# A change to a kernel

A Trainium2 kernel in raw Bass. Each change is traced through the code before it is run; then its result is given, and at the end why.

## The inputs

The reference program's inputs, by name, type and shape:

~~~text
x: float32 [6250, 256]
src: int32 [100000]
dst: int32 [100000]
edge_weight: float32 [100000]
L0_gnn_W_src: float32 [256, 256]
L0_gnn_gamma: float32 [256]
L0_gnn_beta: float32 [256]
L0_ffn_W1: float32 [256, 1024]
L0_ffn_b1: float32 [1024]
L0_ffn_Wg: float32 [1024, 8]
L0_ffn_bg: float32 [8]
L0_ffn_Wd: float32 [8, 1024, 256]
L0_ffn_bd: float32 [8, 256]
L1_gnn_W: float32 [256, 256]
L1_gnn_b: float32 [256]
L1_gnn_W1: float32 [256, 256]
L1_gnn_b1: float32 [256]
L1_gnn_W2: float32 [256, 256]
L1_gnn_b2: float32 [256]
L1_ffn_Wg: float32 [256, 8]
L1_ffn_bg: float32 [8]
L1_ffn_bias: float32 [8]
L1_ffn_W1: float32 [8, 256, 512]
L1_ffn_b1: float32 [8, 512]
L1_ffn_W2: float32 [8, 512, 256]
L1_ffn_b2: float32 [8, 256]
~~~

## The kernel

This version passes the check below. Parts that the changes do not touch are left out, as marked.

~~~python
import numpy as np
import concourse.bass as bass
from concourse import mybir
from concourse.bass import IndirectOffsetOnAxis, ds
F32 = mybir.dt.float32
I32 = mybir.dt.int32
U16 = mybir.dt.uint16
U32 = mybir.dt.uint32
BF16 = mybir.dt.bfloat16
ALU = mybir.AluOpType
ACT = mybir.ActivationFunctionType
AX = mybir.AxisListType
ENG = mybir.EngineType
P = 128
N = 6250
D = 256
T = -(-N // P)
LAST = N - (T - 1) * P
KD = D // P
NE = 100000
CH = -(-NE // P)
EC = CH
EL = NE - (P - 1) * EC
ITEMS = CH + T - 1
IJ = -(-ITEMS // P)
AW = D + 1
# ... lines 27 to 35 left out
GC = 5
# ... lines 37 to 43 left out
HOTS = 8
# ... lines 45 to 47 left out
RING = 12
NCB = 3
G7 = 7
G2 = 2
PER_TILE = -(-ITEMS // T)
MARGIN = 10
STEP = 3
HEADS = -(-T // G2)
# ... lines 56 to 68 left out
def build(nc, x, src, dst, edge_weight, g0_w, g0_gamma, g0_beta, f0_w1, f0_b1, f0_wg, f0_bg, f0_wd,
# ... lines 70 to 72 left out
    sem = nc.alloc_semaphore
    vs = Steps(nc, v, "vector_step_done")
    sort_steps = Steps(nc, v, "sort_step_done")
    def view(reg, off, n, dt=F32, parts=P):
        size = 2 if dt in (BF16, U16) else 4
        v32 = reg[0:parts, off // 4:(off + n * size) // 4]
        return v32 if dt == F32 else v32.bitcast(dt)
    def small(name, n, dt=F32):
        return nc.alloc_sbuf_tensor(name, [P, n], dt)
# ... lines 82 to 85 left out
    X = nc.alloc_sbuf_tensor("x_rows", [P, T, D], F32)
# ... lines 87 to 89 left out
    R = nc.alloc_sbuf_tensor("ring_or_weights", [P, 4096], F32)
    rec_space = nc.alloc_sbuf_tensor("edge_records_by_src", [P, 3 * EC], F32)[:, :]
# ... lines 92 to 94 left out
    dloc = small("item_local_node", IJ * P)
    gidx = small("item_other_node", IJ * P, I32)
    wt = small("item_weight", IJ * P)
    iota = small("iota_row", P)
# ... lines 99 to 119 left out
    bank = [nc.alloc_psum_tensor(f"bank{k}", [P, 512], F32) for k in range(8)]
# ... lines 121 to 141 left out
    acc = view(C, 0, T * AW).rearrange("p (t a) -> p t a", a=AW)
    tail = 4 * T * AW
    kt1 = view(C, tail, EC, BF16)
    mask_e = view(C, tail + 1600, EC, BF16)
    ones_e = view(C, tail + 3200, EC, BF16)
    vals = view(C, tail + 3200, HC * PIECES, BF16).rearrange("p (e n) -> p e n", n=PIECES)
    scan_e = view(C, tail + 6144, EC)
    pos_e = view(C, tail + 9280, EC)
    lo_hot = view(C, tail + 12416, 2 * P).rearrange("p (n c) -> p n c", c=P)
    lo_tmp = view(C, tail + 13440, P)
    neg_lo = view(R, 4 * RING * AW, EC)
    kt1f = view(posr, 0, EC)
    idx1 = view(posr, 0, EC, I32)
    count_scratch = [mask_e, scan_e.bitcast(BF16)[:, 0:EC]]
    runs = view(R, 0, IJ * P * REC).rearrange("p (j e r) -> p j e r", j=IJ, r=REC)
    tb = view(R, 4 * IJ * P * REC, IJ)
    find_at = 4 * IJ * P * REC + 4 * IJ
    find_tmp = view(R, find_at, IJ * T).rearrange("p (j t) -> p j t", t=T)
    find_o = find_at + 4 * IJ * T
    i_first, i_int, i_end, kcount, i_shift = [view(R, find_o + 196 * n, T, I32 if n == 1 else F32) for n in range(5)]
    find_o += 196 * 5
# ... lines 163 to 170 stand in the diff
    row_hot = space(8192, 2 * GC * P, BF16).rearrange("p (b c k) -> p b c k", b=2, c=GC)
    lane_hot = space(10752, GC * LO, BF16).rearrange("p (c k) -> p c k", c=GC)
    spread = space(11392, 2 * GC * PIECES * LO, BF16).rearrange("p (b c n k) -> p b c n k", b=2, c=GC, n=PIECES)
    tile_hot = space(19072, 2 * HOTS * T).rearrange("p (b c t) -> p b c t", b=2, c=HOTS)
    hot_high = space(24576, ECP * HIGH, BF16).rearrange("p (e h) -> p e h", h=HIGH)
    hot_low = space(35584, ECP * LOW, BF16).rearrange("p (e l) -> p e l", l=LOW)
    low_of = space(48128, EC, BF16)
    same_col = view(R, 13312, P)
    row_digits = view(R, 13824, COLS)
    row_digit = view(R, 14272, HIGH)
    own_col = view(R, 14336, P)
    col_sums = view(R, 14848, LOW)
    by_digit = view(R, 14880, HIGH * LOW)
    def by_tile(off):
        return space(off, T * TG)
    own, total, first_at, first_row, rows = [by_tile(22208 + 3332 * n) for n in range(5)]
    whole = space(38868, T * TG, I32)
    rows_g, hit = space(38868, NGRP * T), space(38868, NGRP * T)
# ... lines 189 to 199 left out
    runs2 = view(R, 0, IJ * P * 2).rearrange("p (j e r) -> p j e r", j=IJ, r=2)
    local_int = space(0, IJ * P, I32)
    w0 = view(rec_space, 4 * (2 * EC + NGRP), KD * D).rearrange("p (k n) -> p k n", k=KD)
# ... lines 203 to 206 left out
    w1a = view(R, 0, KD * HID0).rearrange("p (k n) -> p k n", k=KD)
    row_t = view(C, tail + 12416, 2 * D).rearrange("p (n a) -> p n a", n=2)
    wd = view(C, 0, E0 * KH0 * D)
    logits = view(dloc, 0, T * 8).rearrange("p (t e) -> p t e", e=8)
    probs = view(dloc, 4 * T * 8, T * 8).rearrange("p (t e) -> p t e", e=8)
    best = view(gidx[:, :].bitcast(F32), 0, T * 8).rearrange("p (t e) -> p t e", e=8)
    best_at = gidx[:, T * 8:2 * T * 8].rearrange("p (t e) -> p t e", e=8)
    chosen = view(wt, 0, 2 * T)
    r_mask = view(wt, 8 * T, 2 * T)
    r_scan = view(wt, 16 * T, 2 * T)
    r_pos = view(wt, 24 * T, 2 * T)
    r_ones = view(wt, 32 * T, 2 * T)
    r_cnt = view(wt, 40 * T, 8)
    r_off = view(wt, 40 * T + 32, 8)
    r_int = view(wt, 40 * T + 64, 8, I32)
    r_tiles = view(wt, 40 * T + 96, 8)
    r_end = view(wt, 40 * T + 128, 8)
    r_row = view(wt, 40 * T + 160, SLOTS1)
    from_row = view(wt, 40 * T + 160 + 4 * SLOTS1, SLOTS1, I32)
    gate_row = view(dloc, 64 * T, SLOTS1, I32)
    to_row = view(wt, 40 * T + 160 + 8 * SLOTS1, SLOTS1, I32)
# ... lines 228 to 231 left out
    xt = space(4096, 2 * D).rearrange("p (n d) -> p n d", d=D)
    hr = space(6144, 3 * HID0).rearrange("p (n h) -> p n h", h=HID0)
    ht = space(18432, 2 * HID0).rearrange("p (n h) -> p n h", h=HID0)
    b1b = space(26624, HID0)
    wg0 = space(30720, KH0 * 8).rearrange("p (k e) -> p k e", e=8)
    bg0 = space(30720 + 256, 8)
    bd = view(R, 8192, E0 * D)
    red = view(wt, 0, T)
    NG = 4
    hg = space(0, NG * HID0).rearrange("p (n h) -> p n h", h=HID0)
    ys = space(30720, 4 * D).rearrange("p (n d) -> p n d", d=D)
    dm = view(wt, 0, T)
    gcn_w = [view(rec_space, 2048 * n, KD * D).rearrange("p (k n) -> p k n", k=KD) for n in range(3)]
    b2_b = view(rec_space, 6144, D)
    wg1 = view(rec_space, 7168, KD * 8).rearrange("p (k e) -> p k e", e=8)
    bg1 = view(rec_space, 7232, 8)
    bias1 = view(rec_space, 7264, 8)
    def pair(n):
# ... lines 250 to 255 stand in the diff
    best_at1 = space(45056, T * 8, I32).rearrange("p (t e) -> p t e", e=8)
    pairs = [(a, min(G2, T - a)) for a in range(0, T, G2)]
    GROUPS = T // G7
    w1e = view(C, 0, E1 * KD * HID1)
    w2e = view(C, 4 * E1 * KD * HID1, E1 * KH1 * D)
    b1e = view(R, 0, E1 * HID1)
    b2e = view(rec_space, 0, E1 * D)
    gate_t = space(41984, P, F32, 2 * T)
    NX = 5
    xg = space(0, NX * D).rearrange("p (n d) -> p n d", d=D)
    xt3 = space(5120, 3 * D).rearrange("p (n d) -> p n d", d=D)
    h1 = space(8192, 2 * HID1).rearrange("p (n h) -> p n h", h=HID1)
    h1t = space(12288, 2 * HID1).rearrange("p (n h) -> p n h", h=HID1)
    ys1 = space(16384, 4 * D).rearrange("p (n d) -> p n d", d=D)
    NGATE = RING - NX
    slot_gate = space(20480, NGATE).rearrange("p (n o) -> p n o", o=1)
    pads_set, x_padded, consts_begun, consts_made = sem("pads_set"), sem("x_padded"), sem("consts_begun"), sem("consts_made")
    dst_loaded, next_loaded, src_loaded, w_loaded = [sem(f"edge_{k}_loaded") for k in ("dst", "next", "src", "weight")]
    records_made, ready0, fall_known = sem("records_made"), sem("positions_begun"), sem("fall_known")
    counted, ends_summed = sem("counted"), sem("ends_summed")
    fall_summed, placed0, ordered0 = sem("fall_summed"), sem("placed0"), sem("sort_scatters")
    records_copied = sem("records_copied")
    bn_made, bn_used, var_ready, rooted = sem("bn_stats_made"), sem("bn_stats_used"), sem("variance_ready"), sem("rooted")
    shift_ready, applied_v, applied_s = sem("shift_ready"), sem("normed_by_vector"), sem("normed_by_scalar")
    table_written = sem("table_written")
    cf_ready, cf_turned = sem("item_tiles"), sem("item_tiles_turned")
# ... lines 282 to 288 stand in the diff
    lo_done, hi_done, deg_done, neg_lo_made, lo_abs = sem("lo_done"), sem("hi_done"), sem("deg_done"), sem("neg_lo_made"), sem("lo_abs")
    agg1_ready, placed1, first_done = sem("ones_columns_set"), sem("placed1"), sem("first_layer_summed")
    zeroed, ends_out, hots_in = sem("items_zeroed"), sem("ends_out"), sem("hots_set")
    spread_made, spread_summed, rows_merged, rows_stored = [sem(f"spread_{n}") for n in ("made", "summed", "merged", "stored")]
    records_in, normed_again = sem("item_records_loaded"), sem("normed_again")
    edge_scattered = [sem(f"edge_scatters{k}") for k in range(4)]
    w_in, f0_in = sem("gnn0_weights_loaded"), sem("ffn0_weights_loaded")
    rows_turned, turned_copied, prod_made, prod_out, rst_made, pilot_summed = [sem(n) for n in (
        "rows_turned", "rows_copied", "product_made", "product_out", "rst_made", "pilot_summed")]
    centered, squared, var_summed = sem("centered"), sem("squared"), sem("var_summed")
    bn_var, bn_root, wd_in, bn_applied = sem("bn_var"), sem("bn_root"), sem("experts0_loaded"), sem("bn_applied")
    x_in, x_tr, xt_in, h_made, biased, gelud, h_tr, ht_s, ht_v, lg_mm, lg_out = [sem(f"ffn0_{n}") for n in (
        "normed", "x_turned", "x_copied", "h_made", "biased", "gelu", "h_turned", "ht_by_scalar", "ht_by_vector",
        "logits_made", "logits_out")]
    hid_stored = [sem(f"hidden_stored{k}") for k in range(3)]
    sm_in, sm_exp = sem("softmax_shifted"), sem("softmax_exp")
    r_counted, r_summed, r_ready, r_lo, r_hi, r_hi_g, r_used, routed = [sem(f"route_{n}") for n in (
# ... lines 306 to 312 left out
    (scaled, a_tr, a_in, b_mm, b_in, c_mm, c_in, x_mm, x_out, applied2, g_tr, g_in, g_mm, g_out, best_done) = [
        sem(f"head_{n}") for n in ("scaled", "sums_turned", "sums_in", "b_made", "b_in", "c_made", "c_in", "x_made",
                                   "x_out", "normed", "n_turned", "n_in", "gate_made", "gate_out", "best_done")]
# ... lines 316 to 342 left out
    def begin_scalar():
        for k, (a, b) in enumerate(X_PARTS):
            s.dma_start(X[:, a:b, :], x[a * P:b * P, :].rearrange("(t p) d -> p t d", p=P)).then_inc(hid_stored[k], 16)
        s.wait_ge(x_padded, 1)
        s.dma_start(X[0:LAST, T - 1, :], x[(T - 1) * P:N, :]).then_inc(hid_stored[2], 16)
    def make_records_scalar():
# ... lines 349 to 352 left out
        s.activation(rec0[:, :, 0], raw_dst, ACT.Copy)
        s.activation(rec0[:, :, 1], raw_src, ACT.Copy).then_inc(records_made, 1)
        s.activation(rec1[:, :, 1], raw_w, ACT.Copy).then_inc(records_made, 1)
    def digits_vector():
# ... lines 357 to 362 left out
        v.tensor_tensor(hot_high[:, 0:EC, :],
                        iota[:, 0:HIGH * LOW].rearrange("p (h l) -> p h l", l=LOW)[:, :, 0].unsqueeze(1).broadcast_to([P, EC, HIGH]),
                        high_of.unsqueeze(2).broadcast_to([P, EC, HIGH]), ALU.is_equal)
        v.tensor_tensor(hot_low[:, 0:EC, :], iota[:, 0:LOW].unsqueeze(1).broadcast_to([P, EC, LOW]),
                        low_of.unsqueeze(2).broadcast_to([P, EC, LOW]), ALU.is_equal).then_inc(counted, 1)
# ... lines 368 to 374 left out
    def keep_own_columns():
        vs.then(v.tensor_reduce(row_digit[0:COLS], row_digits[0:COLS].rearrange("p (c h) -> p h c", h=HIGH), AX.X, ALU.add))
        v.wait_ge(ends_summed, 1)
        vs.then(v.tensor_tensor(own_col[0:COLS], bank[4][0:COLS, 0:P], same_col[0:COLS], ALU.mult))
        vs.then(v.tensor_reduce(col_sums[0:COLS], own_col[0:COLS].rearrange("p (c l) -> p l c", l=LOW), AX.X, ALU.add))
        v.tensor_tensor(by_digit[0:COLS].rearrange("p (h l) -> p h l", l=LOW),
                        row_digit[0:COLS].unsqueeze(2).broadcast_to([COLS, HIGH, LOW]),
                        col_sums[0:COLS].unsqueeze(1).broadcast_to([COLS, HIGH, LOW]), ALU.mult).then_inc(counted, 1)
# ... lines 383 to 390 left out
    def place_by_dst(t):
        sort_steps.then(v.tensor_scalar(mask_e, kt0, float(t), None, ALU.is_equal))
        sort_steps.then(v.tensor_tensor_scan(scan_e, ones_e, mask_e, offs[:, t:t + 1], ALU.mult, ALU.add))
        sort_steps.then(v.copy_predicated(pos_e, mask_e.bitcast(U16), scan_e))
    def begin_vector():
# ... lines 396 to 399 left out
        v.memset(X[:, T - 1, :], 0.0).then_inc(x_padded, 1)
# ... lines 401 to 405 left out
        v.memset(view(C, raw_end, (4 * T * AW - raw_end) // 4), 0.0).then_inc(consts_begun, 1)
    def order_vector():
        v.wait_ge(next_loaded, EDGES)
        vs.then(v.tensor_tensor(falls, raw_dst, raw_next, ALU.is_gt))
        v.tensor_reduce(small_f[:, :], falls, AX.X, ALU.max).then_inc(fall_known, 1)
# ... lines 411 to 417 left out
        with v.If(is_unordered > 0):
            for t in range(T):
                sort_steps.then(v.tensor_scalar(mask_e, kt0, float(t), None, ALU.is_equal, ALU.add, accum_out=offs[:, t:t + 1]))
# ... lines 421 to 434 left out
    def begin_gpsimd():
        g.iota(iota[:, :], pattern=[[1, P]], base=0, channel_multiplier=0, allow_small_or_imprecise_dtypes=True)
        g.iota(row_id[:, :], pattern=[[P, 2 * T]], base=1, channel_multiplier=1, allow_small_or_imprecise_dtypes=True)
# ... lines 438 to 452 left out
        g.iota(pos_e, pattern=[[1, EC]], base=NE - EL, channel_multiplier=0,
# ... lines 454 to 470 left out
    def norm_stats(a, b):
        at = {}
        for t in range(a, b + 1):
            if t < b:
                if bn["n"] >= 4:
                    v.wait_ge(bn_used, bn["n"] - 3)
                v.bn_stats(stats[:, bn["n"] % 4, :], X[:, t, :]).then_inc(bn_made, 1)
                at[t] = bn["n"]
                bn["n"] += 1
            if t > a:
                v.wait_ge(bn_made, at[t - 1] + 1)
                v.bn_aggr(mv[:, t - 1, :], stats[:, at[t - 1] % 4, :]).then_inc(bn_used, 1)
# ... lines 483 to 497 left out
    def norm_apply(t, to):
        return v.tensor_scalar(to, X[:, t, :], mv[:, t, 0:1], rstd[:, t:t + 1], ALU.subtract, ALU.mult)
# ... lines 500 to 509 left out
    def norm_tiles_scalar(k, to, group0, before):
        for n in range(GROUPS + 1):
# ... lines 512 to 514 left out
            if n:
                a = (n - 1) * G7
                s.wait_ge(shift_ready, k * GROUPS + n)
                for t in range(a + 1, a + G7):
                    s.activation(to[:, t, 0:D], X[:, t, :], ACT.Identity, bias=shift[:, t:t + 1],
# ... lines 520 to 528 left out
    def find_items_vector(k):
# ... lines 530 to 541 left out
        else:
            vs.then(v.tensor_copy(i_end, incl[:, :]))
            vs.then(v.tensor_scalar(i_int.bitcast(F32), iota[:, 0:T], float(PER_TILE), float(PER_TILE + MARGIN),
                                    ALU.mult, ALU.add))
            vs.then(v.tensor_tensor(i_int.bitcast(F32), i_end, i_int.bitcast(F32), ALU.is_gt))
            v.tensor_reduce(late[:, :], i_int.bitcast(F32), AX.X, ALU.max).then_inc(late_known, 1)
            v.wait_ge(late_known, 1)
        vs.then(v.tensor_tensor(find_tmp, i_end.unsqueeze(1).broadcast_to([P, IJ, T]),
                                item_plus_one.unsqueeze(2).broadcast_to([P, IJ, T]), ALU.is_lt))
        vs.then(v.tensor_reduce(ti, find_tmp, AX.X, ALU.add))
        if k == 0:
            vs.then(v.tensor_tensor(find_tmp, iota[:, 0:T].unsqueeze(1).broadcast_to([P, IJ, T]),
                                    ti.unsqueeze(2).broadcast_to([P, IJ, T]), ALU.is_equal))
            vs.then(v.tensor_tensor(find_tmp, find_tmp, i_shift.unsqueeze(1).broadcast_to([P, IJ, T]), ALU.mult))
            vs.then(v.tensor_reduce(cf, find_tmp, AX.X, ALU.add))
# ... lines 557 to 560 left out
        v.tensor_scalar(cf, ti, float(T - 1), float(AW), ALU.min, ALU.mult).then_inc(cf_ready, 1)
# ... lines 562 to 566 left out
    def gather_runs():
        g.wait_ge(runs_known, 1)
        by_run = rec_d.rearrange("(c e) r -> c (e r)", e=P)
        for j in range(IJ):
            g.indirect_dma_start(view(R, j * P * REC * 4, P * REC), None, by_run,
                                 IndirectOffsetOnAxis(ap=ci[:, j:j + 1], axis=0)).then_inc(runs_in, 16)
    FIELDS = (1, 0)
    def take_items_vector():
        v.wait_ge(runs_in, 16 * IJ)
        v.tensor_tensor(runs[:, :, :, 0], runs[:, :, :, 0], tb.unsqueeze(2).broadcast_to([P, IJ, P]),
                        ALU.subtract).then_inc(local_made, 1)
        for n, f in enumerate(FIELDS):
            v.wait_ge(turned, n + 1)
            for j in range(0, IJ, 4):
                cols = slice(j * P, min(IJ, j + 4) * P)
                read = bank[4 + 2 * n + j // 4][:, 0:cols.stop - cols.start]
                if f == 0:
                    v.tensor_copy(dloc[:, cols], read).then_inc(fields_out_v, 1)
                else:
                    v.tensor_scalar(gidx[:, cols], read, float(T * P - 1), None, ALU.min).then_inc(fields_out_v, 1)
# ... lines 587 to 595 left out
    def load_records_sync():
        rec = item_d[0:IJ * P * P, :].rearrange("(j p e) r -> p j (e r)", p=P, e=P)
        y.dma_start(view(R, 0, IJ * P * 2).rearrange("p (j w) -> p j w", j=IJ), rec).then_inc(records_in, 16)
    def take_records_tensor():
        m.wait_ge(records_in, 16)
        for f in range(2):
            for j in range(IJ):
                last = m.transpose(bank[2 + 2 * f + j // 4][:, j % 4 * P:(j % 4 + 1) * P], runs2[:, j, :, f], ident[:, :])
            last.then_inc(turned, 1)
    def take_weights_scalar():
        s.wait_ge(turned, 4)
        for j in range(0, IJ, 4):
            cols = slice(j * P, min(IJ, j + 4) * P)
            s.activation(wt[:, cols], bank[4 + j // 4][:, 0:cols.stop - cols.start],
                         ACT.Copy).then_inc(fields_out_s, 1)
    def take_records_vector():
        v.wait_ge(turned, 3)
        for j in range(0, IJ, 4):
            cols = slice(j * P, min(IJ, j + 4) * P)
            v.tensor_copy(gidx[:, cols], bank[2 + j // 4][:, 0:cols.stop - cols.start]).then_inc(fields_out_v, 1)
        v.wait_ge(fields_out_v, 6)
        vs.then(v.tensor_scalar(local_int, gidx[:, :], P - 1, None, ALU.bitwise_and))
        v.tensor_scalar(gidx[:, :], gidx[:, :], 7, None, ALU.arith_shift_right).then_inc(fields_out_v, 1)
# ... lines 619 to 637 stand in the diff
            v.wait_ge(added, l * ITEMS + i)
# ... lines 639 to 655 stand in the diff
            if i:
                add_sums(l, i - 1, width, nbank, regs)
        add_sums(l, ITEMS - 1, width, nbank, regs)
# ... lines 659 to 670 stand in the diff
            m.matmul(bank[i % nbank][:, 0:width], lhsT=hot,
                     rhs=ring[:, i % RING, 0:width], start=True, stop=True).then_inc(sum_made, 1)
            beside(i)
    def aggregate_gpsimd(l, table, beside):
        g.wait_ge(fields_out_v, (2, 7)[l])
        g.wait_ge(turned, (2, 4)[l])
        g.wait_ge(table_written, 16 * GROUPS * (l + 1))
        for i in range(ITEMS):
            if i >= RING:
                g.wait_ge(sum_made, l * ITEMS + i - RING + 1)
            g.indirect_dma_start(ring[:, i % RING, 0:D], None, table,
                                 IndirectOffsetOnAxis(ap=gidx[:, i:i + 1], axis=0)).then_inc(ring_in[i % RING], 16)
            beside(i)
    def tile_hots(b):
        n = min(HOTS, EC - b * HOTS)
        cols = slice(b * HOTS, b * HOTS + n)
        if b >= 2:
            v.wait_ge(deg_done, (b - 1) * HOTS)
        hot = tile_hot[:, b % 2, 0:n, :]
        vs.then(v.tensor_tensor(hot, iota[:, 0:T].unsqueeze(1).broadcast_to([P, n, T]),
                                kt1f[:, cols].unsqueeze(2).broadcast_to([P, n, T]), ALU.is_equal))
        v.tensor_tensor(hot, hot, rec1[:, cols, 1].unsqueeze(2).broadcast_to([P, n, T]), ALU.mult).then_inc(hi_done, 1)
    def count_sources(t):
        near, far = mask_e[:, 0:HC], mask_e[:, HC:EC]
        vs.then(v.tensor_scalar(near, kt1[:, 0:HC], float(t), None, ALU.is_equal))
        v.tensor_reduce(tg(own)[:, t, 0:NGRP], near.rearrange("p (g e) -> p g e", e=GW1), AX.X, ALU.add)
        vs.then(v.tensor_scalar(far, kt1[:, HC:EC], float(t), None, ALU.is_equal, ALU.add,
                                accum_out=tg(own)[:, t, NGRP:TG]))
    HALF = T * TG - 512
    def sum_sources():
# ... lines 701 to 706 left out
        vs.then(v.tensor_reduce(tot[:, :], tg(total), AX.X, ALU.add))
    def first_places():
# ... lines 709 to 714 left out
        vs.then(v.tensor_tensor(tg(first_at), tg(first_at), tile_shift.unsqueeze(2).broadcast_to([P, T, TG]), ALU.add))
# ... lines 716 to 729 left out
    def rows_in_group():
        vs.then(v.tensor_tensor(row0_g, row0_g, rows_g, ALU.subtract))
        vs.then(v.tensor_copy(group0, gt(row0_g)[:, :, 0]))
        vs.then(v.tensor_tensor(gt(row0_g), gt(row0_g), group0.unsqueeze(2).broadcast_to([P, NGRP, T]), ALU.subtract))
        vs.then(v.tensor_tensor(gt(gap_g), tg(first_row)[:, :, 0:NGRP].rearrange("p t g -> p g t"), gt(row0_g), ALU.subtract))
    def rows_by_partition():
# ... lines 736 to 739 left out
        vs.then(v.tensor_reduce(row_shift, gt(hit), AX.X, ALU.add))
        v.scalar_tensor_tensor(row_at, row_shift, -1.0, row_id[:, 0:1].broadcast_to([P, NGRP]), ALU.add,
# ... lines 742 to 754 left out
    def place_by_src(t):
        v.tensor_scalar(mask_e, kt1, float(t), None, ALU.is_equal)
# ... lines 757 to 764 left out
    def spread_edges(b):
        cols = slice(b * GC, (b + 1) * GC)
        if b >= 2:
            v.wait_ge(spread_summed, b - 1)
        v.tensor_tensor(row_hot[:, b % 2, :, :], iota[:, :].unsqueeze(1).broadcast_to([P, GC, P]),
                        row_of[:, cols].unsqueeze(2).broadcast_to([P, GC, P]), ALU.is_equal)
        vs.then(v.tensor_tensor(lane_hot, iota[:, 0:LO].unsqueeze(1).broadcast_to([P, GC, LO]),
                                lane_of[:, cols].unsqueeze(2).broadcast_to([P, GC, LO]), ALU.is_equal))
        v.tensor_tensor(spread[:, b % 2, :, :, :], lane_hot.unsqueeze(2).broadcast_to([P, GC, PIECES, LO]),
                        vals[:, cols, :].unsqueeze(3).broadcast_to([P, GC, PIECES, LO]), ALU.mult).then_inc(spread_made, 1)
# ... lines 775 to 786 left out
    def beside_first_vector(i):
        if i % HOTS == 4 and (i // HOTS + 1) * HOTS < EC:
            tile_hots(i // HOTS + 1)
# ... lines 790 to 822 left out
    def beside_first_scalar(i):
# ... lines 824 to 827 left out
        s.activation(lo_tmp, iota[:, :], ACT.Abs, bias=neg_lo[:, i:i + 1]).then_inc(lo_abs, 1)
        s.wait_ge(lo_abs, i + 1)
        s.activation(lo_hot[:, i % 2, :], lo_tmp, ACT.Relu, bias=1.0, scale=-1.0).then_inc(lo_done, 1)
    def beside_first_tensor(i):
        j = i - 1
        if 0 <= j < EC:
            m.wait_ge(lo_done, j + 1)
            m.wait_ge(hi_done, j // HOTS + 1)
            m.matmul(bank[7][:, 0:T], lhsT=lo_hot[:, j % 2, :], rhs=tile_hot[:, j // HOTS % 2, j % HOTS, :],
# ... lines 837 to 878 left out
    def first_norm_scalar(n):
        if n < GROUPS:
            norm_root(n + 1, n * G7, n * G7 + G7)
        if n:
            a = (n - 1) * G7
            s.wait_ge(shift_ready, n)
            for t in range(a + 1, a + G7):
                s.activation(XNt[:, t, :], X[:, t, :], ACT.Identity, bias=shift[:, t:t + 1],
                             scale=rstd[:, t:t + 1]).then_inc(applied_s, 1)
            for t in range(a, a + G7):
# ... lines 889 to 891 left out
                s.activation(row_t[:, t % 2, :], bank[t % 2][:, 0:D], ACT.Copy).then_inc(turned_copied, 1)
                if t >= 1:
                    product_out_scalar(t - 1)
    def product_out_scalar(u):
        s.wait_ge(prod_made, u + 1)
        s.activation(XNt[:, u, :], bank[2 + u % 2][:, 0:D], ACT.Copy).then_inc(prod_out, 1)
# ... lines 898 to 909 left out
    def row_product_tensor(u):
# ... lines 911 to 913 left out
        for k in range(KD):
            last = m.matmul(bank[2 + u % 2][:, 0:D], lhsT=row_t[:, u % 2, k * P:(k + 1) * P],
                            rhs=w0[:, k, :], start=k == 0, stop=k == KD - 1)
        last.then_inc(prod_made, 1)
    def source_fields_vector():
# ... lines 919 to 931 left out
        v.memset(ring[:, :, D:AW], 1.0).then_inc(neg_lo_made, 1)
    def first_vector():
# ... lines 934 to 953 left out
        aggregate_vector(0, AW, 4, beside_first_vector)
# ... lines 955 to 968 left out
    def first_tensor():
# ... lines 970 to 986 left out
        aggregate_tensor(0, AW, 4, beside_first_tensor)
    def first_gpsimd():
        gather_runs()
        g.wait_ge(neg_lo_made, 1)
        g.iota(pos_e, pattern=[[1, EC]], base=IJ * P * P - EL, channel_multiplier=0,
# ... lines 992 to 1010 left out
    def acc_tiles_under(e):
        return min(T, -(-(e + 1) * KH0 * D // AW)) if e * KH0 * D < T * AW else 0
# ... lines 1013 to 1025 left out
    def transpose_rows(rows, to):
        for k in range(rows.shape[1] // P):
            last = m.transpose(to[:, k * P:(k + 1) * P], rows[:, k * P:(k + 1) * P], ident[:, :])
        return last
# ... lines 1030 to 1042 left out
    def bn_scalar():
        s.wait_ge(first_done, 1)
        for t in range(T + 2):
            if t < T:
                if t >= 4:
                    s.wait_ge(rst_made, t - 3)
                s.activation(ln_row[:, t % 4, :], X[:, t, :], ACT.Identity, bias=shift[:, t:t + 1],
# ... lines 1050 to 1059 left out
    def bn_vector():
# ... lines 1061 to 1083 left out
        vs.then(v.tensor_tensor(part, part, scale_b.unsqueeze(1).broadcast_to([P, G7, D]), ALU.mult))
        vs.then(v.tensor_tensor(part, part, bias_b.unsqueeze(1).broadcast_to([P, G7, D]), ALU.add))
        v.scalar_tensor_tensor(X[:, 0:G7, :], part, 0.0, X[:, 0:G7, :], ALU.max, ALU.add).then_inc(bn_applied, G7)
# ... lines 1087 to 1091 left out
    def bn_tile(t):
# ... lines 1093 to 1095 left out
        v.scalar_tensor_tensor(X[:, t, :], row, 0.0, X[:, t, :], ALU.max, ALU.add).then_inc(bn_applied, 1)
# ... lines 1097 to 1108 left out
    def ffn0_vector():
        v.wait_ge(f0_in, 80)
        left = G7
        for t in range(T + 3):
# ... lines 1113 to 1119 left out
            if 0 <= u < T:
# ... lines 1121 to 1123 left out
                for half in range(2):
                    cols = slice(half * 512, half * 512 + 512)
                    v.wait_ge(h_made, 2 * u + half + 1)
                    v.tensor_tensor(hr[:, u % 3, cols], bank[2 + half][:, :], b1b[:, cols], ALU.add).then_inc(biased, 1)
# ... lines 1128 to 1141 left out
    def ffn0_scalar():
        rooted_groups = 1
        for t in range(T + 2):
# ... lines 1145 to 1147 left out
            if t < T:
# ... lines 1149 to 1151 left out
                s.activation(xt[:, t % 2, :], bank[t % 2][:, 0:D], ACT.Copy).then_inc(xt_in, 1)
            u = t - 1
            if 0 <= u < T:
                for half in range(2):
                    cols = slice(half * 512, half * 512 + 512)
                    s.wait_ge(biased, 2 * u + half + 1)
                    s.activation(hr[:, u % 3, cols], hr[:, u % 3, cols], ACT.Gelu).then_inc(gelud, 1)
            u = t - 2
            if 0 <= u < T:
# ... lines 1161 to 1163 left out
                s.activation(ht[:, u % 2, 0:512], bank[4][:, :], ACT.Copy).then_inc(ht_s, 1)
    def ffn0_tensor():
        m.wait_ge(f0_in, 80)
        for t in range(T + 3):
# ... lines 1168 to 1173 left out
            if 0 <= u < T:
                m.wait_ge(xt_in, u + 1)
                for half in range(2):
                    if u >= 1:
                        m.wait_ge(biased, 2 * u + half - 1)
                    cols = slice(half * 512, half * 512 + 512)
                    for k in range(KD):
                        last = m.matmul(bank[2 + half][:, :], lhsT=xt[:, u % 2, k * P:(k + 1) * P], rhs=w1a[:, k, cols],
                                        start=k == 0, stop=k == KD - 1)
# ... lines 1183 to 1203 left out
    def choose0_vector():
        vs.then(v.tensor_reduce(red, logits, AX.X, ALU.max))
        v.tensor_tensor(probs, logits, red.unsqueeze(2).broadcast_to([P, T, 8]), ALU.subtract).then_inc(sm_in, 1)
        v.wait_ge(sm_exp, 1)
        vs.then(v.tensor_reduce(red, probs, AX.X, ALU.add))
        vs.then(v.reciprocal(red, red))
        vs.then(v.tensor_tensor(probs, probs, red.unsqueeze(2).broadcast_to([P, T, 8]), ALU.mult))
# ... lines 1211 to 1218 left out
    def route_vector(l, ncol, slots, row, on_gpsimd):
        vs.then(v.memset(r_ones, 1.0))
        for e in range(8):
            vs.then(v.tensor_scalar(r_mask[:, 0:ncol], chosen[:, 0:ncol], float(e), None, ALU.is_equal, ALU.add,
# ... lines 1223 to 1232 left out
        for e in range(8):
            vs.then(v.tensor_scalar(r_mask[:, 0:ncol], chosen[:, 0:ncol], float(e), None, ALU.is_equal))
# ... lines 1235 to 1243 left out
        for c in range(ncol):
            if c >= 4:
                v.wait_ge(r_used, l * T + c - 3)
            v.tensor_scalar(lo_row[:, c % 4, :], iota[:, :], r_pos[:, c:c + 1], row_id[:, c:c + 1],
                            ALU.is_equal, ALU.mult).then_inc(r_lo, 1)
            if c not in on_gpsimd:
                v.tensor_scalar(hi_row[:, c % 4, 0:slots], iota[:, 0:slots], r_mask[:, c:c + 1], None,
                                ALU.is_equal).then_inc(r_hi, 1)
        cmp = gidx[0:1, 0:slots * 8].bitcast(F32).rearrange("p (i e) -> p i e", e=8)
        vs.then(v.tensor_tensor(cmp, r_end[0:1].unsqueeze(1).broadcast_to([1, slots, 8]),
                                iota[0:1, 0:slots].unsqueeze(2).broadcast_to([1, slots, 8]), ALU.is_le))
        vs.then(v.tensor_reduce(r_row[0:1, 0:slots], cmp, AX.X, ALU.add))
# ... lines 1256 to 1259 left out
        vs.then(v.tensor_scalar(empty, got, 0.0, beyond, ALU.is_equal, ALU.mult))
# ... lines 1261 to 1280 left out
    def route_gpsimd(l, slots, on_gpsimd):
        g.wait_ge(r_ready, l + 1)
        for c in on_gpsimd:
            if c >= 4:
                g.wait_ge(r_used, l * T + c - 3)
            g.tensor_scalar(hi_row[:, c % 4, 0:slots], iota[:, 0:slots], r_mask[:, c:c + 1], None,
                            ALU.is_equal).then_inc(r_hi_g, 1)
# ... lines 1288 to 1313 left out
    def moe0_scalar():
        for i in range(SLOTS0):
# ... lines 1316 to 1318 left out
            s.activation(ht[:, i % 2, 0:512], bank[2 * (i % 2)][:, :], ACT.Copy).then_inc(e_ht_s, 1)
# ... lines 1320 to 1372 left out
    def combine(n):
# ... lines 1374 to 1376 left out
        for t in range(G7):
            last = v.scalar_tensor_tensor(X[:, n * G7 + t, :], buf[:, t, :], gate[:, n * G7 + t:n * G7 + t + 1],
                                          X[:, n * G7 + t, :], ALU.mult, ALU.add)
# ... lines 1380 to 1402 left out
        norm_tiles_scalar(1, acc, 2 * GROUPS, lambda n: combine_loads_by(s, n))
        take_weights_scalar()
    def second_table_sync():
        wait_scattered_rows(y)
        y.wait_ge(deg_inv, 1)
        y.wait_ge(e_mm, SLOTS0)
        norm_tiles_sync(1, acc, lambda n: combine_loads_by(y, n))
        for k in range(4):
            y.wait_ge(edge_scattered[k], 16 * len(range(k, EC - HC, 4)))
        load_records_sync()
        for w_sb, w in zip(gcn_w, (g1_w, g1_w1, g1_w2)):
            y.dma_start(w_sb, w.rearrange("(k p) n -> p k n", p=P)).then_inc(gw_in, 16)
        y.dma_start(b2_b, g1_b2.partition_broadcast(P)).then_inc(gw_in, 16)
        y.dma_start(bcol[:, 0:2], g1_b.rearrange("(k p) -> p k", p=P), allow_slow_non_contiguous=True).then_inc(gw_in, 16)
        y.dma_start(bcol[:, 2:4], g1_b1.rearrange("(k p) -> p k", p=P), allow_slow_non_contiguous=True).then_inc(gw_in, 16)
        y.dma_start(wg1, f1_wg.rearrange("(k p) e -> p k e", p=P)).then_inc(gw_in, 16)
        y.dma_start(bg1, f1_bg.partition_broadcast(P)).then_inc(gw_in, 16)
# ... lines 1420 to 1432 stand in the diff
        def heads(i):
# ... lines 1434 to 1440 stand in the diff
                    last = v.max(best1[:, t, :], logits1[:, t, :])
                last.then_inc(best_done, 1)
                v.wait_ge(best_done, 2 * gi + 1)
                for t in range(a, a + n):
                    last = v.max_index(best_at1[:, t, :].bitcast(U32), best1[:, t, :], logits1[:, t, :])
                last.then_inc(best_done, 1)
            for gi in due(when, 7, i):
                a, n = pairs[gi]
                v.wait_ge(rooted, group[gi])
                v.reciprocal(rstd[:, a:a + n], rstd[:, a:a + n]).then_inc(head_steps, 1)
                v.wait_ge(head_steps, gi + 1)
                if gi >= 3:
                    v.wait_ge(g_tr, gi - 2)
                    v.wait_ge(hid_stored[gi % 3], 16 * (hid_stores(gi % 3) + gi // 3))
                for j in range(n):
                    last = norm_apply(a + j, norm2[:, gi % 3, j, :])
                last.then_inc(applied2, 1)
# ... lines 1458 to 1464 stand in the diff
            for gi in due(when, 2, i):
                a, n = pairs[gi]
                v.wait_ge(a_tr, gi + 1)
# ... lines 1468 to 1474 stand in the diff
                    v.wait_ge(added, ITEMS + min(i - 1, ITEMS))
                for t in range(a, a + n):
                    last = v.tensor_scalar(acc[:, t, 0:D], acc[:, t, 0:D], deg[:, t:t + 1], None, ALU.mult)
                last.then_inc(scaled, 1)
        def beside(i):
            if i == 16:
                v.tensor_tensor(bg1, bg1, bias1, ALU.add).then_inc(bias_added, 1)
                v.wait_ge(bias_added, 1)
            if i >= 20 and i % 8 == 0 and (i - 20) // 8 < T:
                t = (i - 20) // 8
# ... lines 1485 to 1491 stand in the diff
        bn["n"], bn["groups"] = start_n, start_groups
        return ends
    bias_added, head_steps = sem("bias_added"), sem("head_rstd")
    def second_scalar(when):
        for i in range(head_ends(when)):
            for gi in due(when, 8, i):
                a, n = pairs[gi]
# ... lines 1499 to 1505 stand in the diff
            for gi in due(when, 4, i):
                a, n = pairs[gi]
                s.wait_ge(c_mm, gi + 1)
# ... lines 1509 to 1515 stand in the diff
                a, n = pairs[gi]
                s.wait_ge(b_mm, gi + 1)
# ... lines 1518 to 1524 stand in the diff
        def product(bk, w_sb, frm, n):
            for c in range(KD):
                for k in range(KD):
                    last = m.matmul(bk[:, c * G2 * P:c * G2 * P + n * P], lhsT=w_sb[:, k, c * P:(c + 1) * P],
                                    rhs=frm[:, k, 0:n * P], start=k == 0, stop=k == KD - 1)
            return last
        def heads(i):
# ... lines 1532 to 1584 stand in the diff
        for gi in range(HEADS):
            a, n = pairs[gi]
            y.wait_ge(applied2, gi + 1)
            y.dma_start(tab2[a * P:(a + n) * P, :].rearrange("(t p) d -> p t d", p=P),
                        norm2[:, gi % 3, 0:n, :]).then_inc(hid_stored[gi % 3], 16)
            y.wait_ge(x_out, gi + 1)
            if a + n < T:
                y.dma_start(out[a * P:(a + n) * P, :].rearrange("(t p) d -> p t d", p=P),
                            X[:, a:a + n, :]).then_inc(x_stored, 16)
            else:
                y.dma_start(out[(T - 1) * P:N, :], X[0:LAST, T - 1, :]).then_inc(x_stored, 16)
    def by_lateness(engine, eng, program):
        engine.wait_ge(gw_in, GW)
        engine.wait_ge(late_known, 1)
        is_late = reg_values(eng, late[0:1, 0:1], 1)[0]
        with engine.If(is_late > 0):
            program(when_late)
        with engine.Else():
            ends = program(when_on_time)
        return ends
    def ffn1_sync():
        y.wait_ge(best_done, 2 * HEADS)
        y.wait_ge(g_mm, HEADS)
        y.wait_ge(g_in, HEADS)
        y.wait_ge(added, ITEMS + ITEMS)
        for e in range(E1):
            y.dma_start(w1e[:, e * KD * HID1:(e + 1) * KD * HID1].rearrange("p (k n) -> p k n", k=KD),
# ... lines 1612 to 1619 left out
    def ffn1_vector():
# ... lines 1621 to 1631 left out
        route_vector(1, 2 * T, SLOTS1, KD * HID1, ON_GPSIMD)
        v.wait_ge(ew_in, EW)
        regs = {}
        for i in range(SLOTS1 + 1):
            if i < SLOTS1:
                if i % 4 == 0:
                    regs[i // 4] = reg_values(ENG.DVE, texp[0:1, i:i + min(4, SLOTS1 - i)], 7 * KD * HID1)
# ... lines 1639 to 1641 left out
                v.tensor_tensor(h1[:, i % 2, :], bank[2 + i % 2][:, :],
                                b1e[:, ds(regs[i // 4][i % 4] // KD, HID1)], ALU.add).then_inc(biased, 1)
# ... lines 1644 to 1655 left out
    def ffn1_scalar():
# ... lines 1657 to 1659 left out
        s.activation(gate_t, bank[3][0:2 * T, 0:P], ACT.Copy).then_inc(gates_copied, 1)
        for i in range(SLOTS1 + 2):
            if i < SLOTS1:
# ... lines 1663 to 1665 left out
                s.activation(xt3[:, i % 3, :], bank[i % 2][:, 0:D], ACT.Copy).then_inc(xt_in, 1)
# ... lines 1667 to 1672 left out
    def ffn1_tensor():
# ... lines 1674 to 1681 left out
        for i in range(SLOTS1 + 1):
            slot_rows_transposed(i + 1)
            if i < SLOTS1 and i % 4 == 0:
                regs[i // 4] = reg_values(ENG.PE, texp[0:1, i:i + min(4, SLOTS1 - i)], 7 * KD * HID1)
# ... lines 1686 to 1691 left out
            if i < SLOTS1:
# ... lines 1693 to 1695 left out
                for k in range(KD):
                    last = m.matmul(bank[2 + i % 2][:, :], lhsT=xt3[:, i % 3, k * P:(k + 1) * P],
                                    rhs=w1e[:, ds(regs[i // 4][i % 4] + k * HID1, HID1)], start=k == 0, stop=k == KD - 1)
# ... lines 1699 to 1812 left out
~~~

## The check

Each version is built for the chip and then run in the instruction-level simulator with its race detector on. The run must end, and the outputs must be finite and agree with the reference within bounds. A version can fail by a data race, a semaphore race, a deadlock, NaN or inf, wrong values, a read of memory that it has not written, or a refusal by the build. The simulator fills memory that was never written with NaN and refuses most reads of bytes that still belong to an earlier tile. The race detector takes semaphore waits and drains, with what follows from them, as order. Queue order serves between TensorE's matmuls and transposes, except in the row-tile case below; on another engine it does not order a compute instruction's write after an earlier compute instruction's read, whatever the distance. It also counts as data races, when nothing orders them, two engines on one PSUM bank and 32-partition quadrant, reads included; two matmuls from different row tiles of one tiling mode into one bank and quadrant; and two Pool instructions in which different Q7 cores both read or both write the same 16 partitions, the cores being counted from each operand's start partition. A wait on an engine's compute instruction covers its earlier compute instructions. Most reads of SBUF or PSUM bytes last written under another tensor's name are refused, padding included.

## Change 1, to the kernel above

~~~diff
--- before.py
+++ after.py
@@ -163,8 +163,6 @@
     ti, cf = [view(R, find_o + 28 * n, IJ) for n in range(2)]
     ci = view(R, find_o + 28 * 2, IJ, I32)
     ring = view(R, 0, RING * AW).rearrange("p (n a) -> p n a", a=AW)
-    after_ring = 4 * RING * AW
-    onehot = view(R, after_ring, 4 * P).rearrange("p (n c) -> p n c", c=P)
     def space(off, n, dt=F32, parts=P):
         return view(XN, off, n, dt, parts)
     hot1 = space(0, 2 * HOTS * P).rearrange("p (n c) -> p n c", c=P)
@@ -250,6 +248,7 @@
         return space(2048 * n, KD * G2 * P).rearrange("p (k n) -> p k n", k=KD)
     at_b, bt_b, ct_b = [pair(0), pair(1)], [pair(2), pair(3)], [pair(4), pair(5)]
     xt2 = space(12288, 2 * G2 * D).rearrange("p (n a) -> p n a", n=2)
+    hot2 = space(24576, 2 * HOTS * P).rearrange("p (n c) -> p n c", c=P)
     norm2 = space(16384, 3 * G2 * D).rearrange("p (n t d) -> p n t d", n=3, d=D)
     logits1 = space(40960, T * 8).rearrange("p (t e) -> p t e", e=8)
     best1 = space(43008, T * 8).rearrange("p (t e) -> p t e", e=8)
@@ -282,7 +281,7 @@
     runs_known, runs_in = sem("runs_known"), sem("runs_gathered")
     local_made, turned = sem("local_made"), sem("records_turned")
     fields_out_v, fields_out_s = sem("fields_out_v"), sem("fields_out_s")
-    hot_made, sum_made, added = sem("onehot_made"), sem("rows_summed"), sem("added")
+    sum_made, added = sem("rows_summed"), sem("added")
     ring_in = [sem(f"ring{k}") for k in range(RING)]
     def ring_loads(l, k):
         return l * len(range(k, ITEMS, RING))
@@ -619,19 +618,21 @@
         v.tensor_copy(dloc[:, :], local_int).then_inc(fields_out_v, 1)
         v.wait_ge(fields_out_v, 8)
         v.wait_ge(fields_out_s, 2)
-    def one_hots(b):
+    HOT_BATCHES = -(-ITEMS // HOTS)
+    def one_hots(l, b):
         n = min(HOTS, ITEMS - b * HOTS)
+        cols = slice(b * HOTS, b * HOTS + n)
         if b >= 2:
-            v.wait_ge(sum_made, (b - 1) * HOTS)
-        at = b % 2 * HOTS
-        v.tensor_tensor(hot1[:, at:at + n, :], iota[:, :].unsqueeze(1).broadcast_to([P, n, P]),
-                        dloc[:, b * HOTS:b * HOTS + n].unsqueeze(2).broadcast_to([P, n, P]),
-                        ALU.is_equal).then_inc(hots_in, 1)
-    def one_hot(i):
-        if i >= 4:
-            v.wait_ge(sum_made, ITEMS + i - 3)
-        v.tensor_scalar(onehot[:, i % 4, :], iota[:, :], dloc[:, i:i + 1], wt[:, i:i + 1],
-                        ALU.is_equal, ALU.mult).then_inc(hot_made, 1)
+            v.wait_ge(sum_made, l * ITEMS + (b - 1) * HOTS)
+        hot = (hot1, hot2)[l][:, b % 2 * HOTS:b % 2 * HOTS + n, :]
+        equal = v.tensor_tensor(hot, iota[:, :].unsqueeze(1).broadcast_to([P, n, P]),
+                                dloc[:, cols].unsqueeze(2).broadcast_to([P, n, P]), ALU.is_equal)
+        if l == 0:
+            equal.then_inc(hots_in, 1)
+        else:
+            equal.then_inc(hots_in, 1)
+            v.wait_ge(hots_in, HOT_BATCHES + 2 * b + 1)
+            v.tensor_tensor(hot, hot, wt[:, cols].unsqueeze(2).broadcast_to([P, n, P]), ALU.mult).then_inc(hots_in, 1)
     def add_sums(l, i, width, nbank, regs):
         v.wait_ge(sum_made, l * ITEMS + i + 1)
         if i:
@@ -639,17 +640,11 @@
         into = view(C, 0, T * AW)[:, ds(regs[i // 8][i % 8], width)]
         v.tensor_tensor(into, bank[i % nbank][:, 0:width], into, ALU.add).then_inc(added, 1)
     def aggregate_vector(l, width, nbank, beside):
-        if l:
-            one_hot(0)
-            one_hot(1)
-        else:
-            one_hots(0)
+        one_hots(l, 0)
         regs = {}
         for i in range(ITEMS):
-            if l and i + 2 < ITEMS:
-                one_hot(i + 2)
-            if not l and i % HOTS == 1 and (i // HOTS + 1) * HOTS < ITEMS:
-                one_hots(i // HOTS + 1)
+            if i % HOTS == 1 and (i // HOTS + 1) * HOTS < ITEMS:
+                one_hots(l, i // HOTS + 1)
             beside(i)
             if i % 8 == 0:
                 regs[i // 8] = reg_values(ENG.DVE, toff[i // P:i // P + 1, i % P:i % P + min(8, ITEMS - i)], (T - 1) * AW)
@@ -659,12 +654,8 @@
         v.wait_ge(added, l * ITEMS + ITEMS)
     def aggregate_tensor(l, width, nbank, beside):
         for i in range(ITEMS):
-            if l:
-                m.wait_ge(hot_made, i + 1)
-                hot = onehot[:, i % 4, :]
-            else:
-                m.wait_ge(hots_in, i // HOTS + 1)
-                hot = hot1[:, i % (2 * HOTS), :]
+            m.wait_ge(hots_in, HOT_BATCHES + 2 * (i // HOTS) + 2 if l else i // HOTS + 1)
+            hot = (hot1, hot2)[l][:, i % (2 * HOTS), :]
             m.wait_ge(ring_in[i % RING], 16 * (ring_loads(l, i % RING) + i // RING + 1))
             if i >= nbank:
                 m.wait_ge(added, l * ITEMS + i - nbank + 1)
@@ -1420,13 +1411,14 @@
         y.dma_start(bias1, f1_bias.partition_broadcast(P)).then_inc(gw_in, 16)
     GW = 16 * 9
     def when_late(gi, n):
-        return ITEMS + gi + n
+        return ITEMS + 12 * gi + n
     def when_on_time(gi, n):
         return PER_TILE * min(T, G2 * (gi + 1)) + MARGIN + 1 + STEP * n
     def due(when, n, i):
         return [gi for gi in range(HEADS) if when(gi, n) == i]
     def head_ends(when):
         return 1 + max(when(gi, n) for gi in range(HEADS) for n in range(11))
+    SUM_BANKS, PING, PONG = 6, bank[6], bank[7]
     def second_vector(when):
         start_n, start_groups = bn["n"], bn["groups"]
         group = {}
@@ -1434,7 +1426,7 @@
             for gi in due(when, 10, i):
                 a, n = pairs[gi]
                 v.wait_ge(g_mm, gi + 1)
-                v.tensor_tensor(logits1[:, a:a + n, :], bank[7][:, 0:n * 8].rearrange("p (t e) -> p t e", e=8),
+                v.tensor_tensor(logits1[:, a:a + n, :], PONG[:, 0:n * 8].rearrange("p (t e) -> p t e", e=8),
                                 bg1.unsqueeze(1).broadcast_to([P, n, 8]), ALU.add).then_inc(g_out, 1)
                 v.wait_ge(g_out, gi + 1)
                 for t in range(a, a + n):
@@ -1458,7 +1450,7 @@
             for gi in due(when, 6, i):
                 a, n = pairs[gi]
                 v.wait_ge(x_mm, gi + 1)
-                v.tensor_tensor(X[:, a:a + n, :], bank[5][:, 0:n * D].rearrange("p (t d) -> p t d", d=D),
+                v.tensor_tensor(X[:, a:a + n, :], PONG[:, 0:n * D].rearrange("p (t d) -> p t d", d=D),
                                 X[:, a:a + n, :], ALU.add).then_inc(x_out, 1)
                 v.wait_ge(x_out, gi + 1)
                 group[gi] = norm_stats(a, a + n)
@@ -1468,7 +1460,7 @@
                 if gi >= 2:
                     v.wait_ge(b_mm, gi - 1)
                 v.tensor_copy(at_b[gi % 2][:, :, 0:n * P],
-                              bank[2][:, :].rearrange("p (k n) -> p k n", k=KD)[:, :, 0:n * P]).then_inc(a_in, 1)
+                              PING[:, :].rearrange("p (k n) -> p k n", k=KD)[:, :, 0:n * P]).then_inc(a_in, 1)
             for gi in due(when, 0, i):
                 a, n = pairs[gi]
                 if i:
@@ -1485,7 +1477,7 @@
                 v.tensor_tensor(X[:, t, :], X[:, t, :], b2_b, ALU.add).then_inc(bias_added, 1)
                 v.wait_ge(bias_added, t + 2)
             heads(i)
-        aggregate_vector(1, D, 2, beside)
+        aggregate_vector(1, D, SUM_BANKS, beside)
         for i in range(ITEMS, head_ends(when)):
             heads(i)
         ends = bn["n"], bn["groups"]
@@ -1499,7 +1491,7 @@
                 s.wait_ge(g_tr, gi + 1)
                 if gi >= 2:
                     s.wait_ge(g_mm, gi - 1)
-                s.activation(xt2[:, gi % 2, 0:n * D], bank[6][:, 0:n * D], ACT.Copy).then_inc(g_in, 1)
+                s.activation(xt2[:, gi % 2, 0:n * D], PING[:, 0:n * D], ACT.Copy).then_inc(g_in, 1)
             for gi in due(when, 6, i):
                 a, n = pairs[gi]
                 norm_root(3 * GROUPS + gi + 1, a, a + n)
@@ -1509,7 +1501,7 @@
                 if gi >= 2:
                     s.wait_ge(x_mm, gi - 1)
                 for c in range(KD):
-                    last = s.activation(ct_b[gi % 2][:, c, 0:n * P], bank[4][:, c * G2 * P:c * G2 * P + n * P],
+                    last = s.activation(ct_b[gi % 2][:, c, 0:n * P], PING[:, c * G2 * P:c * G2 * P + n * P],
                                         ACT.Relu, bias=bcol[:, 2 + c:3 + c])
                 last.then_inc(c_in, 1)
             for gi in due(when, 3, i):
@@ -1518,7 +1510,7 @@
                 if gi >= 2:
                     s.wait_ge(c_mm, gi - 1)
                 for c in range(KD):
-                    last = s.activation(bt_b[gi % 2][:, c, 0:n * P], bank[3][:, c * G2 * P:c * G2 * P + n * P],
+                    last = s.activation(bt_b[gi % 2][:, c, 0:n * P], PONG[:, c * G2 * P:c * G2 * P + n * P],
                                         ACT.Identity, bias=bcol[:, c:c + 1])
                 last.then_inc(b_in, 1)
     def second_tensor(when):
@@ -1532,53 +1524,46 @@
             for gi in due(when, 9, i):
                 a, n = pairs[gi]
                 m.wait_ge(g_in, gi + 1)
-                if gi >= 1:
-                    m.wait_ge(g_out, gi)
+                m.wait_ge(x_out, gi + 1)
                 for j in range(n):
                     for k in range(KD):
-                        last = m.matmul(bank[7][:, j * 8:(j + 1) * 8],
+                        last = m.matmul(PONG[:, j * 8:(j + 1) * 8],
                                         lhsT=xt2[:, gi % 2, j * D + k * P:j * D + (k + 1) * P],
                                         rhs=wg1[:, k, :], start=k == 0, stop=k == KD - 1)
                 last.then_inc(g_mm, 1)
             for gi in due(when, 8, i):
                 a, n = pairs[gi]
                 m.wait_ge(applied2, gi + 1)
-                if gi >= 1:
-                    m.wait_ge(g_in, gi)
                 for j in range(n):
-                    last = transpose_rows(norm2[:, gi % 3, j, :], bank[6][:, j * D:(j + 1) * D])
+                    last = transpose_rows(norm2[:, gi % 3, j, :], PING[:, j * D:(j + 1) * D])
                 last.then_inc(g_tr, 1)
             for gi in due(when, 5, i):
                 a, n = pairs[gi]
                 m.wait_ge(c_in, gi + 1)
-                if gi >= 1:
-                    m.wait_ge(x_out, gi)
                 for j in range(n):
                     for k in range(KD):
-                        last = m.matmul(bank[5][:, j * D:(j + 1) * D], lhsT=ct_b[gi % 2][:, k, j * P:(j + 1) * P],
+                        last = m.matmul(PONG[:, j * D:(j + 1) * D], lhsT=ct_b[gi % 2][:, k, j * P:(j + 1) * P],
                                         rhs=gcn_w[2][:, k, :], start=k == 0, stop=k == KD - 1)
                 last.then_inc(x_mm, 1)
             for gi in due(when, 4, i):
                 m.wait_ge(b_in, gi + 1)
-                if gi >= 1:
-                    m.wait_ge(c_in, gi)
-                product(bank[4], gcn_w[1], bt_b[gi % 2], pairs[gi][1]).then_inc(c_mm, 1)
+                product(PING, gcn_w[1], bt_b[gi % 2], pairs[gi][1]).then_inc(c_mm, 1)
             for gi in due(when, 3, i):
                 m.wait_ge(a_in, gi + 1)
                 if gi >= 1:
-                    m.wait_ge(b_in, gi)
-                product(bank[3], gcn_w[0], at_b[gi % 2], pairs[gi][1]).then_inc(b_mm, 1)
+                    m.wait_ge(g_out, gi)
+                product(PONG, gcn_w[0], at_b[gi % 2], pairs[gi][1]).then_inc(b_mm, 1)
             for gi in due(when, 1, i):
                 a, n = pairs[gi]
                 m.wait_ge(scaled, gi + 1)
                 if gi >= 1:
-                    m.wait_ge(a_in, gi)
+                    m.wait_ge(g_in, gi)
                 for k in range(KD):
                     for j in range(n):
-                        last = m.transpose(bank[2][:, (k * G2 + j) * P:(k * G2 + j + 1) * P],
+                        last = m.transpose(PING[:, (k * G2 + j) * P:(k * G2 + j + 1) * P],
                                            acc[:, a + j, k * P:(k + 1) * P], ident[:, :])
                 last.then_inc(a_tr, 1)
-        aggregate_tensor(1, D, 2, heads)
+        aggregate_tensor(1, D, SUM_BANKS, heads)
         for i in range(ITEMS, head_ends(when)):
             heads(i)
     def second_sync(when):
~~~

### Trace

1. The hunks in order.
 - `onehot` and `after_ring` leave R.
 - `hot2` is added in XN at byte 24576.
 - `hot_made` is dropped.
 - `one_hot(i)` goes, and `one_hots(l, b)` serves both layers on `hots_in`.
 - `aggregate_vector` and `aggregate_tensor` use batches in layer 1.
 - `when_late` goes from `gi + n` to `12 * gi + n`; `when_on_time` is unchanged. `SUM_BANKS = 6`, `PING = bank[6]`, `PONG = bank[7]`.
 - Vector and scalar heads read PING or PONG instead of banks 2 to 7.
 - Tensor heads write PING or PONG with altered waits; both aggregates take 6 sum banks.

2. Constants: T = 49, D = 256, ITEMS = 782 + 48 = 830, IJ = 7, HEADS = 25, PER_TILE = ceil(830/49) = 17, HOT_BATCHES = 104.

3. Does `hot2` overlap live data in XN? It holds 2·8·128·4 = 8192 bytes, 24576 to 32768. During layer 1 the pairs end at 12288, `xt2` at 16384 and `norm2` at 22528, and `logits1` starts at 40960. The gap is free among the printed layer 1 views. Earlier owners are `ht` (to 26624), `b1b`, `wg0` and `ys` (30720 to 34816). `second_table_sync` has `wait_scattered_rows(y)` and `y.wait_ge(e_mm, SLOTS0)` before `load_records_sync`, and that leads through `records_in` and `turned` to the vector engine. Earlier vector accesses are covered by `v.wait_ge(fields_out_v, 8)` and scalar ones by `v.wait_ge(fields_out_s, 2)`. The allocation is still XN's, named `normed`. The body of `wait_scattered_rows` is left out, so its reach is taken from its name only.

4. Are the `hots_in` numbers right? Layer 0 ends at 104. In layer 1, batch 0 `equal` makes 105, `v.wait_ge(hots_in, 104 + 0 + 1)` is met, and the mult makes 106. The tensor wait for item 0 is 104 + 0 + 2 = 106. Middle batch 50: 205, then 206; items 400 to 407 wait for 206. Last batch 103 has n = 830 − 824 = 6, reaching 312, and item 829 waits for 104 + 206 + 2 = 312. The same-engine read after write from `equal` to mult has its own wait. The values agree.

5. Reuse of a half: batch 2 at i = 9 waits for `sum_made` ≥ 830 + 8, so items 0 to 7 are summed. The vector engine had already passed `add_sums` of item 7 at i = 8, so this wait cannot block. The last refill, batch 103, is issued at i = 817 and waits for 830 + 816; item 815 was added at i = 816. `hot2[:, i % 16]` picks the matching slot. The product is is_equal times `wt`, the same value as the removed `tensor_scalar`. All operands are F32 in SBUF with free-dimension broadcasts, legal for the vector engine.

6. Sum banks 0 to 5 in layer 1: the record transposes used banks 2 to 5, read by vector and scalar. The first matmul waits for `hots_in` 106, which follows the waits for `fields_out_v` 8 and `fields_out_s` 2. Later items wait for `added` ≥ 830 + i − 5, so item 6 waits until item 0 has left bank 0. The Trainium skill's PSUM page says two engines on one bank and quadrant collide at any address, so whole-bank ordering is what counts, and these waits give it.

7. PING within one head: stage 1 writes and vector stage 2 reads (`a_in`). Stage 4 writes after `b_in`, which follows `b_mm`, which followed the wait on `a_in`. Scalar reads and `c_in` is awaited at stage 5; stage 8 then writes and scalar reads it (`g_in`). PONG: stage 3 writes, `b_in` is awaited at 4, stage 5 writes, `x_out` is awaited at 9, stage 9 writes, and `g_out` is awaited by the next head's stage 3. Within one head the chain is closed.

8. Across heads: stage 1 of head gi runs `m.wait_ge(g_in, gi)`, which needs head gi−1 through stage 8, since each head increments `g_in` once. The tensor engine itself must have issued stage 8 of head gi−1 (`g_tr`) before reaching that wait. Does the schedule keep them in that order?
 - Late: heads are 12 apart. Stage 8 of gi−1 is at 12gi − 4 and stage 1 of gi at 12gi + 1, both relative to ITEMS. Order holds, and stage 9 at 12gi − 3 and vector stage 10 at 12gi − 2 precede stage 3.
 - On time, gi = 0: base 17·2 + 11 = 45, stage 8 at 69, stage 10 at 75. gi = 1: base 79, stage 1 at 82. Order holds, 34 apart.
 - Middle, gi = 12: base 17·26 + 11 = 453, stage 1 at 456. gi = 11: base 419, stage 8 at 443. Order holds.
 - Last pair, gi = 23: min(49, 48) = 48, base 816 + 11 = 827, stage 8 at 851. gi = 24: min(49, 50) = 49, base 833 + 11 = 844, stage 1 at 847. Here the distance is only 17, and stage 1 of head 24 comes at 847, before stage 8 of head 23 at 851.

9. Following this: at i = 847 the tensor engine runs `m.wait_ge(scaled, 25)` and then `m.wait_ge(g_in, 24)`. Heads 0 to 22 give 23. The 24th comes from scalar stage 8 of head 23, which first does `s.wait_ge(g_tr, 24)`. That `g_tr` increment is on a transpose issued by the tensor engine at i = 851, behind the blocked wait in its own stream. Nothing else printed increments `g_in` or `g_tr` in between. The cycle is tensor wait, scalar wait, tensor instruction. The removed wait was `m.wait_ge(a_in, gi)`, whose vector stage 2 for head 23 lies at 833, so the old form did not close this cycle.

10. Which branch runs? `late` is set when some `i_end` exceeds 17t + 27. Evenly spread edges give about 16 to 16.5(t + 1), and a random cumulative deviation is one or two items, inside the margin of 10. So `is_late` should be 0 and the Else branch with `when_on_time` should run. Only inputs with strongly skewed sources would take the late schedule, where the cycle is absent.

11. Weighing: batches, counters, `hot2` bytes and bank ordering all close, and no race is seen earlier. The blocked wait at i = 847 holds on every engine timing of the on-time branch, because it is fixed by issue order. The forecast is a deadlock in the last head of the second layer.

Verdict before the run: it deadlocks (chance of passing: 4 in 100).

### Result

The version deadlocked.

~~~text
DeadlockException: Deadlock detected!
simulate(): machine quiescent with 29 timeline(s) still parked — deadlock:
  core 0 I-31282: parked on SemWait { wait: SyncWait { sync_type: semaphore, id: 229, ant_name: Some("head_sums_turned"), wait_mode: sem_ge_imm, wait_value: Some(25), wait_reg: None }, receive_overhead_ns: 11 }
  core 0 I-39955: parked on SemWait { wait: SyncWait { sync_type: semaphore, id: 238, ant_name: Some("head_n_turned"), wait_mode: sem_ge_imm, wait_value: Some(24), wait_reg: None }, receive_overhead_ns: 4 }
  core 0 I-456: parked on SemWait { wait: SyncWait { sync_type: semaphore, id: 237, ant_name: Some("head_normed"), wait_mode: sem_ge_imm, wait_value: Some(25), wait_reg: None }, receive_overhead_ns: 0 }
  core 0 I-61224: parked on SemWait { wait: SyncWait { sync_type: semaphore, id: 239, ant_name: Some("head_n_in"), wait_mode: sem_ge_imm, wait_value: Some(24), wait_reg: None }, receive_overhead_ns: 29 }
  core 0 I-83348: parked on SemWait { wait: SyncWait { sync_type: semaphore, id: 203, ant_name: Some("route_ready"), wait_mode: sem_ge_imm, wait_value: Some(2), wait_reg: None }, receive_overhead_ns: 35 }
[cut]
~~~

## Trying a fix

Steps 8 and 9 found this: `head_n_in` ≥ 24 is the tensor stage 1 wait of head 24, and `head_n_turned` ≥ 24 the scalar stage 8 wait of head 23. Dropping `min(T, ...)` starts the last head 34 items after head 23 and keeps the two-bank scheme.

~~~diff
--- before.py
+++ after.py
@@ -1414,5 +1414,5 @@
         return ITEMS + 12 * gi + n
     def when_on_time(gi, n):
-        return PER_TILE * min(T, G2 * (gi + 1)) + MARGIN + 1 + STEP * n
+        return PER_TILE * G2 * (gi + 1) + MARGIN + 1 + STEP * n
     def due(when, n, i):
         return [gi for gi in range(HEADS) if when(gi, n) == i]
~~~

Head 24 now has base 861: stage 1 falls at 864, after stage 8 of head 23 at 851, and stage 3 at 870, after its stage 10 at 857. `head_ends` grows to 892 for every engine, since all take it from `when`. Other heads keep their places. The remaining risk is a race that the deadlock hid, or a left-out user of the `hot2` bytes; the printed waits order both banks, so passing is likely. Chance of passing: 87 in 100.

The patched version passed the check.

The run confirms that moving head 24 alone removes the deadlock, and nothing else failed behind it; the patched version was not run on a chip. The patch cures the fault. It gives up the overlap of heads 23 and 24. By count, `STEP = 2` would also serve, since 14 trips are fewer than 17; untested. In the forecast, "for every engine, since all take it from `when`" is false: the printed sync loop is `for gi in range(HEADS)`.

## Why change 1 failed

The deciding rule comes from the code: a wait may not precede, in its own stream, the instruction on which its increment depends. The Trainium skill's page on debugging hangs names unsatisfiable semaphore waits as a cause, so a chip would hang too (not run).

Before the change the same cap on the last head was harmless. Stage 1 waited for `a_in`, which stage 2 of the head before supplies, and each stage had its own bank.

The trace in hindsight. The forecast was right. Step 8 decided it by running the last pair as well as the middle ones, and step 9 followed the wait to its source.

Step 3's list of earlier owners is incomplete: `hot_high` (from byte 24576) and the first `by_tile` views (from 22208), among others, also lie over `hot2`. The patched version keeps `hot2`, so this did no harm.

Step 3 rested partly on the left-out body of `wait_scattered_rows`, and step 10 on an estimate of the input. The result settles step 10: a repair to `when_on_time` alone passes, so the Else branch ran. The patched version keeps `hot2`, the `hots_in` counts and the six sum banks, so the check raises nothing on them.

To carry over. When stages that had a buffer each, such as a PSUM bank, are made to share one, the wait for the previous user moves to a later stage. Compute the issue trip of that stage for every adjacent pair, above all the last where a `min` shortens the spacing, and confirm it precedes the new wait in the same engine's stream.
